# A change to a kernel

A Trainium2 kernel in raw Bass. Each change is traced through the code before it is run; then its result is given, and at the end why.

## The inputs

From the reference program:

~~~python
kernel_name = 'mk_adj_resnorm_d2_adj_r2_18570c'
_drawn_inputs = setup_inputs
def setup_inputs(seed: int=0):
    np.random.seed(seed)
    _w = jnp.asarray
    def _rec_inputs():
        import jax
        import jax.numpy as jnp
        _gk = jax.random.key(seed)
        x = -0.0005207 + 1.001 * jax.random.normal(jax.random.fold_in(_gk, 1), (4096, 128), jnp.float32)
        _a = jax.random.bernoulli(jax.random.fold_in(_gk, 2), 0.00390625, (4096, 4096))
        _a = jnp.logical_or(_a, jnp.swapaxes(_a, -1, -2))
        _a = jnp.logical_or(_a, jnp.eye(4096, dtype=bool))
        _af = _a.astype(jnp.float32)
        _af = _af * jax.random.uniform(jax.random.fold_in(_gk, 3), (4096, 4096), jnp.float32, 0.05, 5.41998)
        adj = _af
        return (x, adj)
    x, adj = _rec_inputs()
    def _L0_gnn_setup():
        import jax, jax.numpy as jnp
        import numpy as np
        N = 4096
        C = 128
        key = jax.random.key(seed)
        k1, k2, k3 = jax.random.split(key, 3)
        x = jax.random.normal(k1, (N, C), dtype=jnp.float32)
        evals = jax.random.uniform(k2, (N,), dtype=jnp.float32)
        evecs = jax.random.normal(k3, (N, N), dtype=jnp.float32)
        t = jnp.ones((1,), dtype=jnp.float32)
        return {'x': x, 'evals': evals, 'evecs': evecs, 't': t}
    _L0_gnn_all = _L0_gnn_setup()
    _L0_gnn_in = {k: v for k, v in _L0_gnn_all.items() if k in ('evals', 't')}
    del _L0_gnn_all
    def _L1_gnn_setup():
        import jax, jax.numpy as jnp
        import numpy as np
        key = jax.random.key(seed)
        k1, k2, k3, k4 = jax.random.split(key, 4)
        N, H = (4096, 128)
        inputs = jax.random.normal(k1, (N, H), dtype=jnp.float32)
        adj = jax.random.uniform(k2, (N, N), dtype=jnp.float32)
        W = jax.random.normal(k3, (H, H), dtype=jnp.float32)
        b = jax.random.normal(k4, (H,), dtype=jnpp.float32) if False else jax.random.normal(k4, (H,), dtype=jnp.float32)
        return {'inputs': inputs, 'adj': adj, 'W': W, 'b': b}
    _L1_gnn_all = _L1_gnn_setup()
    _L1_gnn_in = {k: v for k, v in _L1_gnn_all.items() if k in ('W', 'b')}
    del _L1_gnn_all
    return {'x': x, 'adj': adj, 'L0_gnn_evals': _L0_gnn_in['evals'], 'L0_gnn_t': _L0_gnn_in['t'], 'L1_gnn_W': _L1_gnn_in['W'], 'L1_gnn_b': _L1_gnn_in['b']}
def setup_inputs(seed=0):
    import zlib
    import numpy as np
    out = dict(_drawn_inputs(seed))
    spreads = {}
    factors = {}
    for name, (base, spread) in spreads.items():
        noise = np.random.default_rng([zlib.crc32(name.encode()), seed]).standard_normal(out[name].shape)
        drawn = base * np.exp(spread * noise) if base else spread * noise
        out[name] = jnp.asarray(drawn.astype(out[name].dtype))
    for name, factor in factors.items():
        out[name] = (out[name] * factor).astype(out[name].dtype)
    return out
~~~

## The kernel

This version passes the check below.

~~~python
import concourse.bass as bass
from concourse import mybir
from contextlib import ExitStack
from dataclasses import dataclass
@dataclass(frozen=True)
class Load:
    group: int
    wide: int
    buf: int
@dataclass(frozen=True)
class Step:
    load: int
    last_of_load: bool
    group: int
    unit: int
    half: int
    spectral: bool
    graph: bool
    visit: int
def spectral_then_graph_conv(nc, x, adj, evals, t, W, b, out):
    f32 = mybir.dt.float32
    f32r = mybir.dt.float32r
    ALU = mybir.AluOpType
    ACT = mybir.ActivationFunctionType
    P = 128
    N, C = x.shape
    assert C == P and N % (4 * P) == 0
    R = 4
    CW = 512
    NG = N // (R * P)
    NK = N // CW
    JB = CW // P
    NU = NG // 2
    PAIRS = 2 * NK
    LAST = NG - 1
    RING1 = 4
    RING = 6
    LAG = 3
    AHEAD = 2
    BUFS = 4
    BUFS3 = 6
    EPS = 1e-5
    QP = 32
    QN = P // QP
    RB = CW // QP
    WQ = 2 * CW // QN
    assert NG == NK == 8 and JB == R == QN
    def wides2(g):
        newest = (g - 1) // 2 if g else NU - 1
        known = [u for u in range(NU) if 2 * u + 1 < g and u != newest]
        unknown = [u for u in range(NU) if 2 * u + 1 >= g and u != newest]
        order = []
        while known or unknown:
            if unknown:
                order.append(unknown.pop(0))
            if known:
                order.append(known.pop(0))
        return order + [newest]
    ORDER3 = [(0, 0), (0, 1), (0, 2), (1, 1), (0, 3), (1, 2), (1, 3), (2, 1), (6, 3), (2, 2), (2, 3), (3, 2), (5, 3),
              (3, 3), (4, 2), (4, 3)]
    LOADS2 = [(g, u) for g in range(NG) for u in wides2(g)]
    WORK = []
    for n, (g, u) in enumerate(LOADS2):
        units = (2 * u + 1, 2 * u) if 2 * u + 1 == g else (2 * u, 2 * u + 1)
        for f in units:
            WORK.append((n, f, True, f < g, g))
            if n % NU == NU - 1 and g >= 2 and g % 2 == 0 and f == 2 * u:
                WORK.append((n - NU, g - 1, False, True, g))
    for i, (g, u) in enumerate(ORDER3):
        if i == 4:
            WORK.append((len(LOADS2) - 1, LAST, False, True, NG))
        for f in (2 * u, 2 * u + 1):
            WORK.append((len(LOADS2) + i, f, False, True, NG))
    NL = len(LOADS2) + len(ORDER3)
    LAST_STEP = [2 * max(i for i, w in enumerate(WORK) if w[0] == n) + 1 for n in range(NL)]
    LOADS = []
    END_OF_2 = 2 * max(i for i, w in enumerate(WORK) if w[2]) + 1
    free_at = {u: u - NU for u in range(BUFS)}
    for n, (g, u) in enumerate(LOADS2 + ORDER3):
        if n == len(LOADS2):
            free_at.update({u: END_OF_2 + RING for u in range(BUFS, BUFS3)})
        buf = min(free_at, key=free_at.get)
        LOADS.append(Load(g, u, buf))
        free_at[buf] = LAST_STEP[n]
    STEP = [Step(n, 2 * i + half == LAST_STEP[n], LOADS[n].group, f, half, spectral, graph, visit)
            for i, (n, f, spectral, graph, visit) in enumerate(WORK) for half in range(2)]
    STEPS = len(STEP)
    BEFORE = [next((m for m in range(n - 1, -1, -1) if LOADS[m].buf == LOADS[n].buf), None) for n in range(NL)]
    WHOLE_FROM = NK // 2
    def whole(s):
        st = STEP[s]
        return st.half == 1 and st.unit >= WHOLE_FROM and (st.visit < 3 and st.spectral or st.visit == NG)
    SPLIT = [s for s in range(STEPS) if not whole(s)]
    SPLIT_COUNT = {s: i + 1 for i, s in enumerate(SPLIT)}
    def on_vector(s):
        if STEP[s].visit == NG:
            return SPLIT_COUNT[s] % 10 == 0
        return SPLIT_COUNT[s] % 4 == 0 if STEP[s].visit < 3 else s % 4 == 2
    DVE_LO = [s for s in SPLIT if on_vector(s)]
    POOL_LO = [s for s in SPLIT if not on_vector(s)]
    LO_BY_DVE = {s: i + 1 for i, s in enumerate(DVE_LO)}
    LO_BY_POOL = {s: i + 1 for i, s in enumerate(POOL_LO)}
    LATE_POOL = [q for q in range(PAIRS) if q % 4 == 1]
    LATE_DVE = [q for q in range(PAIRS) if q % 4 != 1]
    FIRST2 = [min(s for s in range(STEPS) if STEP[s].spectral and STEP[s].group == g) for g in range(NG)]
    END2 = [max(s for s in range(STEPS) if STEP[s].spectral and STEP[s].group == g) for g in range(NG)]
    END3 = [max(s for s in range(STEPS) if STEP[s].graph and STEP[s].group == g) for g in range(NG)]
    ENDINGS = sorted(range(NG), key=END3.__getitem__)
    KEPT1_END = max(s for s in range(STEPS) if STEP[s].graph and STEP[s].group == 1 and STEP[s].visit < NG)
    BANK3 = {0: 7, 1: 2, 2: 3, 3: 4, 4: 5, 5: 6, 6: 7, 7: 2}
    LATE3 = {0: 0, 1: 1}
    def bank3(g, visit):
        return LATE3[g] if visit == NG and g in LATE3 else BANK3[g]
    FIRST3 = {}
    for s in range(STEPS):
        if STEP[s].graph:
            FIRST3.setdefault((STEP[s].group, bank3(STEP[s].group, STEP[s].visit)), s)
    FIRST_OF_BANK = set(FIRST3.values())
    POSITIONS = STEPS + LAG + 15
    def since2(p, g):
        return p - (END2[g] + LAG + 1)
    def since3(p, row):
        return p - (END3[ENDINGS[row]] + LAG + 1)
    def landed(n):
        return 16 * QN * sum(1 for m in range(n + 1) if LOADS[m].buf == LOADS[n].buf)
    def slot(s):
        return (s + RING1) % RING
    adj_x = adj.rearrange("(g p r) (k w) -> g k p r w", r=R, p=P, w=CW)
    x_n = x.rearrange("(g p r) c -> g p (r c)", p=P, r=R)
    adj_q = adj.rearrange("(v a e n) (u q w) -> v e u q n a w", v=NU, e=2, n=QP, q=QN, w=WQ)
    x_v = x.rearrange("(u a e h r) c -> u e a h (r c)", u=NU, e=2, h=QP // R, r=R)
    out_v = out.rearrange("(u a e h r) c -> u e a h (r c)", u=NU, e=2, h=QP // R, r=R)
    scratch = out[0:N // P].rearrange("a c -> (a c)")
    deg_by_tile = scratch.rearrange("(g p r) -> p g r", p=P, r=R)
    deg_by_group = scratch.rearrange("(u a e h r) -> u e a h r", u=NU, e=2, h=QP // R, r=R)
    def spread(a, m):
        return a.rearrange("p (i m) -> p m i", m=JB)[:, m]
    ctx = ExitStack()
    with ctx:
        def sb(name, shape, dt=f32):
            return ctx.enter_context(nc.sbuf_tensor(name, shape, dt))
        def sem(name):
            return ctx.enter_context(nc.semaphore(name))
        raw = sb("raw", [P, NK, R, CW])
        hi = sb("hi", [P, RING, 2 * CW], f32r)
        with nc.sbuf_tensor("vt", [P, RING, 2 * CW], f32) as vt:
            pass
        lo = sb("lo", [P, RING, 2 * CW], f32r)
        x_sb = sb("x_sb", [P, NG, R * C])
        with nc.sbuf_tensor("ev_t", [NU, 2 * CW], f32) as ev_t, nc.sbuf_tensor("ev_v", [NU, 2 * CW], f32) as ev_v:
            pass
        with nc.sbuf_tensor("late_raw", [P, BUFS3 - BUFS, 2 * R * CW], f32) as late_raw:
            pass
        s_hi = sb("s_hi", [P, N // P * C], f32r)
        s_lo = sb("s_lo", [P, N // P * C], f32r)
        with nc.sbuf_tensor("xg_hi", [P, 2, R * C], f32r) as xg_hi, \
                nc.sbuf_tensor("xg_lo", [P, 2, R * C], f32r) as xg_lo, \
                nc.sbuf_tensor("spec", [P, 2, 2 * CW], f32) as spec, nc.sbuf_tensor("xn", [P, 2, R * C], f32) as xn, \
                nc.sbuf_tensor("rsum", [P, NG, R * NK], f32) as rsum:
            pass
        p_hi = sb("p_hi", [P, N // P * C], f32r)
        p_lo = sb("p_lo", [P, N // P * C], f32r)
        full = sb("full", [P, NK - WHOLE_FROM, 2 * C])
        stage = sb("stage", [P, 2, CW])
        saves = sb("saves", [P, 2, CW])
        ones = sb("ones", [1, P])
        ident = sb("ident", [P, P])
        w_sb = sb("w_sb", [P, C])
        b_bc = sb("b_bc", [P, C])
        t_bc = sb("t_bc", [P, 1])
        neg_t = sb("neg_t", [P, 1])
        coef = sb("coef", [P, NK, JB])
        rows = sb("rows", [P, NG, R])
        deg = sb("deg", [P, NG, R])
        rdeg_tile = sb("rdeg_tile", [P, NG, R])
        rdeg = sb("rdeg", [P, NG, R])
        stats = sb("stats", [P, 2, R, 6])
        mv = sb("mv", [P, 2, R, 2])
        eps_sb = sb("eps_sb", [P, R])
        mhalf = sb("mhalf", [P, R])
        veps = sb("veps", [P, 2, R])
        rstd = sb("rstd", [P, 2, R])
        neg_mean = sb("neg_mean", [P, 2, R])
        shift = sb("shift", [P, 2, R])
        ps = ctx.enter_context(nc.psum_tensor("ps", [P, 8, CW], f32))
        def load_buffer(n):
            buf = LOADS[n].buf
            if buf >= BUFS:
                return late_raw[:, buf - BUFS, :]
            return raw[:, 2 * buf:2 * buf + 2].rearrange("p k r w -> p (k r w)")
        def acc2(g):
            return ps[:, g % 2, :]
        def acc3(g, visit):
            return ps[:, bank3(g, visit), :]
        raw_in = [sem(f"raw_in{k}") for k in range(NK)]
        block_in = [sem(f"block_in{u}") for u in range(BUFS3)]
        xn_in = [sem("xn_in_even"), sem("xn_in_odd")]
        x_in = [sem("x_in_even"), sem("x_in_odd")]
        w_in, b_in, ev_in, t_in, deg_out, deg_in = map(sem, ("w_in", "b_in", "ev_in", "t_in", "deg_out", "deg_in"))
        stored = sem("stored")
        ident0, ident_ready, mhalf_ready, eps_ready, ones_ready = map(
            sem, ("ident0", "ident_ready", "mhalf_ready", "eps_ready", "ones_ready"))
        negt_ready, ev_turned, evT_done, coef_ready = map(sem, ("negt_ready", "ev_turned", "evT_done", "coef_ready"))
        xhi_ready, x_ready = sem("xhi_ready"), sem("x_ready")
        hi1_ready, lo1_ready, pool_lo1_ready, mm1_done = map(sem, ("hi1_ready", "lo1_ready", "pool_lo1_ready", "mm1_done"))
        spec_out, sT_done, shi_ready, s_ready = map(sem, ("spec_out", "sT_done", "shi_ready", "s_ready"))
        vturned, hi_ready, lo_ready, pool_lo_ready, mm_done = map(
            sem, ("vturned", "hi_ready", "lo_ready", "pool_lo_ready", "mm_done"))
        acc_out, accT_done, h_ready, st2, mv2, ag2, ve2, pw2, rs2, x1_ready = map(
            sem, ("acc_out", "accT_done", "h_ready", "st2", "mv2", "ag2", "ve2", "pw2", "rs2", "x1_ready"))
        x1T_done, x1T_ready, xw_done, phi_ready, p_ready, saved = map(
            sem, ("x1T_done", "x1T_ready", "xw_done", "phi_ready", "p_ready", "saved"))
        deg_s, sum3, sumT_done, tanh_ready, y_ready = map(
            sem, ("deg_s", "sum3", "sumT_done", "tanh_ready", "y_ready"))
        st3, mv3, ag3, ve3, pw3, rs3, out_ready = map(sem, ("st3", "mv3", "ag3", "ve3", "pw3", "rs3", "out_ready"))
        def wait_lo1(eng, q):
            if q in LATE_POOL:
                eng.wait_ge(pool_lo1_ready, LATE_POOL.index(q) + 1)
            else:
                eng.wait_ge(lo1_ready, PAIRS * LAST + LATE_DVE.index(q) + 1)
        def wait_lo(eng, s):
            if on_vector(s):
                eng.wait_ge(lo_ready, LO_BY_DVE[s])
            else:
                eng.wait_ge(pool_lo_ready, LO_BY_POOL[s])
        def wait_slot(eng, s):
            if s >= RING:
                eng.wait_ge(mm_done, s - RING + 1)
            elif slot(s) < RING1:
                eng.wait_ge(mm1_done, PAIRS * LAST + PAIRS - RING1 + slot(s) + 1)
        def wait_buffer(eng, n):
            if LOADS[n].buf >= BUFS and BEFORE[n] is None:
                eng.wait_ge(mm_done, END2[LAST] + 1)
            elif BEFORE[n] is None:
                halves = range(4 * LOADS[n].buf, 4 * LOADS[n].buf + 4)
                wait_lo1(eng, max(q for q in halves if q in LATE_POOL))
                wait_lo1(eng, max(q for q in halves if q in LATE_DVE))
            else:
                eng.wait_ge(vturned, LAST_STEP[BEFORE[n]] + 1)
        def load_quarters(eng, n, quarters):
            ld = LOADS[n]
            for q in quarters:
                eng.dma_start(load_buffer(n)[q * QP:(q + 1) * QP].rearrange("p (a w) -> p a w", w=WQ),
                              adj_q[ld.group // 2, ld.group % 2, ld.wide, q]).then_inc(block_in[ld.buf], 16)
        blk = ctx.enter_context(nc.Block())
        @blk.sync
        def _(sp):
            def load1(src, k, freed=None, count=None):
                if freed is not None:
                    sp.compute_val(src.offset * 4)
                    sp.wait_ge(freed, count)
                sp.dma_start(raw[:, k], src).then_inc(raw_in[k], 16)
            def load_xn(v, par):
                sp.dma_start(xn[:, par, :], x_n[v]).then_inc(xn_in[par], 16)
            def visit1(v, par, v_index):
                for k in range(NK):
                    load1(adj_x[v_index, k], k, lo1_ready, (v - 1) * PAIRS + (2 * k + 2))
                    if k == 3 and par is not None:
                        sp.wait_ge(x_ready, v)
                        load_xn(v_index + 1, par)
            load_xn(0, 0)
            for k in range(NK):
                load1(adj_x[0, k], k)
                if k == 3:
                    load_xn(1, 1)
            with sp.Fori(0, NU - 1) as d:
                visit1(2 * d + 1, 0, 2 * d + 1)
                visit1(2 * d + 2, 1, 2 * d + 2)
            visit1(LAST, None, LAST)
            for n in range(NL):
                wait_buffer(sp, n)
                load_quarters(sp, n, (0, 1))
                g = n // NU
                if n % NU == NU - 1 and g < NG:
                    sp.dma_start(x_sb[:, g, :], x_v[g // 2, g % 2]).then_inc(x_in[g % 2], 16)
                if n == 2 * NU - 1:
                    sp.wait_ge(deg_s, 3)
                    sp.dma_start(deg_by_tile, rdeg_tile[:, :, :]).then_inc(deg_out, 16)
                if n == 3 * NU - 1:
                    sp.wait_ge(deg_out, 16)
                    for h in range(NG):
                        sp.dma_start(rdeg[:, h, :], deg_by_group[h // 2, h % 2]).then_inc(deg_in, 16)
        @blk.gpsimd
        def _(pool):
            nc.gpsimd.memset(ident[:, :], 0.0).then_inc(ident0, 1)
            pool.wait_ge(ident0, 1)
            nc.gpsimd.affine_select(out=ident[:, :], in_=ident[:, :], compare_op=ALU.not_equal, fill=1.0,
                                    base=0, pattern=[[-1, P]], channel_multiplier=1).then_inc(ident_ready, 1)
            nc.gpsimd.memset(mhalf[:, :], -0.5).then_inc(mhalf_ready, 1)
            nc.gpsimd.memset(eps_sb[:, :], EPS).then_inc(eps_ready, 1)
            nc.gpsimd.memset(ones[:, :], 1.0).then_inc(ones_ready, 1)
            pool.wait_ge(mhalf_ready, 1)
            pool.wait_ge(eps_ready, 1)
            for q in LATE_POOL:
                k, h = q // 2, q % 2
                pool.wait_ge(hi1_ready, PAIRS * LAST + (q + 1))
                nc.gpsimd.tensor_tensor(lo[:, q % RING1, :],
                                        raw[:, k, 2 * h:2 * h + 2, :].rearrange("p r n -> p (r n)"),
                                        hi[:, q % RING1, :].bitcast(f32), ALU.subtract).then_inc(pool_lo1_ready, 1)
            def inverse_deviation(par, n, mv_sem, ve_sem, pw_sem, rs_sem):
                pool.wait_ge(mv_sem, n + 1)
                nc.gpsimd.tensor_tensor(veps[:, par, :], mv[:, par, :, 1], eps_sb[:, :], ALU.add).then_inc(ve_sem, 1)
                pool.wait_ge(ve_sem, n + 1)
                nc.gpsimd.tensor_tensor(rstd[:, par, :], veps[:, par, :], mhalf[:, :], ALU.pow).then_inc(pw_sem, 1)
                pool.wait_ge(pw_sem, n + 1)
                nc.gpsimd.tensor_tensor(shift[:, par, :], neg_mean[:, par, :], rstd[:, par, :], ALU.mult)\
                    .then_inc(rs_sem, 1)
            for p in range(POSITIONS):
                if p < STEPS and not whole(p) and not on_vector(p):
                    pool.wait_ge(hi_ready, SPLIT_COUNT[p])
                    nc.gpsimd.tensor_tensor(lo[:, slot(p), :], vt[:, slot(p), :], hi[:, slot(p), :].bitcast(f32),
                                            ALU.subtract).then_inc(pool_lo_ready, 1)
                for g in range(NG):
                    if since2(p, g) == 4:
                        inverse_deviation(g % 2, g, mv2, ve2, pw2, rs2)
                for row in range(NG):
                    if since3(p, row) == 5:
                        inverse_deviation(row % 2, row, mv3, ve3, pw3, rs3)
        @blk.scalar
        def _(act):
            act.dma_start(t_bc[:, :], t.rearrange("(a n) -> a n", a=1).to_broadcast([P, 1])).then_inc(t_in, 16)
            act.dma_start(ev_t[:, :], evals.rearrange("(u w) -> u w", u=NU)).then_inc(ev_in, 16)
            act.dma_start(w_sb[:, :], W).then_inc(w_in, 16)
            act.dma_start(b_bc[:, :], b.rearrange("(a n) -> a n", a=1).to_broadcast([P, C])).then_inc(b_in, 16)
            act.wait_ge(evT_done, 1)
            act.wait_ge(negt_ready, 1)
            nc.scalar.activation(coef[:, :, :].rearrange("p (u e) m -> p u (e m)", e=2),
                                 ps[:, 0, :2 * JB * NU].rearrange("p (c u) -> p u c", u=NU), ACT.Exp,
                                 scale=neg_t[:, 0:1]).then_inc(coef_ready, 1)
            def split_x(count, par):
                act.wait_ge(xn_in[par], 16 * count)
                nc.scalar.activation(xg_hi[:, par, :], xn[:, par, :], ACT.Copy).then_inc(xhi_ready, 1)
            def chunk1(v, k):
                act.wait_ge(raw_in[k], 16 * v + 16)
                for h in range(2):
                    q = 2 * k + h
                    if not (isinstance(v, int) and v == 0 and q < RING1):
                        act.wait_ge(mm1_done, PAIRS * v + (q - RING1 + 1))
                    for r in (2 * h, 2 * h + 1):
                        last = nc.scalar.activation(hi[:, q % RING1, (r % 2) * CW:(r % 2 + 1) * CW],
                                                    raw[:, k, r, :], ACT.Copy,
                                                    accum_out=rsum[:, v, r * NK + k:r * NK + k + 1])
                    last.then_inc(hi1_ready, 1)
            def visit1(v, par, next_count):
                for k in range(NK):
                    chunk1(v, k)
                    if k == NK // 2:
                        split_x(next_count, 1 - par)
            def hi_step(s):
                act.wait_ge(vturned, s + 1)
                if not whole(s):
                    wait_slot(act, s)
                    nc.scalar.activation(hi[:, slot(s), :], vt[:, slot(s), :], ACT.Copy).then_inc(hi_ready, 1)
                more_loads(s)
            def more_loads(s):
                n = STEP[s].load
                if s == LAST_STEP[n] and n in BEFORE:
                    load_quarters(act, BEFORE.index(n), (2, 3))
            split_x(1, 0)
            visit1(0, 0, 1)
            with act.Fori(0, (NG - 2) // 2) as d:
                visit1(2 * d + 1, 1, d + 2)
                visit1(2 * d + 2, 0, d + 2)
            for i in range(NK + 4):
                if i < NK:
                    chunk1(LAST, i)
                if i >= 3 and i % 2 == 1 and i // 2 - 1 < NU:
                    wait_buffer(act, i // 2 - 1)
                    load_quarters(act, i // 2 - 1, (2, 3))
                if 0 <= (k := i - 4) < NK:
                    act.wait_ge(sT_done, k // 2 + 1)
                    if k == 0:
                        act.wait_ge(coef_ready, 1)
                    for jj in range(JB):
                        j = k * JB + jj
                        last = nc.scalar.activation(s_hi[:, j * C:(j + 1) * C], ps[:, k, jj * C:(jj + 1) * C],
                                                    ACT.Copy, scale=coef[:, k, jj:jj + 1])
                    if k >= WHOLE_FROM:
                        for jj in (2, 3):
                            last = nc.scalar.activation(full[:, k - WHOLE_FROM, (jj - 2) * C:(jj - 1) * C],
                                                        ps[:, k, jj * C:(jj + 1) * C], ACT.Copy,
                                                        scale=coef[:, k, jj:jj + 1])
                    last.then_inc(shi_ready, 1)
                if i >= NK + 2:
                    hi_step(i - NK - 2)
            def normalise(src, par, g, n, rs_sem, done):
                act.wait_ge(rs_sem, n + 1)
                for r in range(R):
                    last = nc.scalar.activation(x_sb[:, g, r * C:(r + 1) * C], src[:, r * C:(r + 1) * C], ACT.Identity,
                                                bias=shift[:, par, r:r + 1], scale=rstd[:, par, r:r + 1])
                last.then_inc(done, 1)
            def ending2(g, since):
                if since == 0:
                    act.wait_ge(mm_done, END2[g] + 1)
                    nc.scalar.activation(stage[:, 0, :], acc2(g), ACT.Copy).then_inc(acc_out, 1)
                if since == 7:
                    normalise(acc2(g), g % 2, g, g, rs2, x1_ready)
                if since == 9:
                    act.wait_ge(x1T_done, g + 1)
                    for r in range(R):
                        last = nc.scalar.activation(
                            stage[:, 1, :].rearrange("c (m q h r) -> c r q m h", m=JB, q=QN, r=R)[:, r],
                            acc2(g)[:, r * P:(r + 1) * P].rearrange("c (q m h) -> c q m h", q=QN, m=JB), ACT.Copy)
                    last.then_inc(x1T_ready, 1)
                if since == 11:
                    act.wait_ge(xw_done, g + 1)
                    if g >= WHOLE_FROM:
                        nc.scalar.activation(full[:, g - WHOLE_FROM, :], acc2(g)[:, 2 * C:4 * C], ACT.Copy)
                    nc.scalar.activation(p_hi[:, g * R * C:(g + 1) * R * C], acc2(g), ACT.Copy).then_inc(phi_ready, 1)
                    if g == 0:
                        nc.scalar.activation(saves[:, 0, :], acc3(0, 0), ACT.Copy).then_inc(saved, 1)
            def ending3(row, since):
                g, par = ENDINGS[row], row % 2
                acc = acc3(g, NG)
                if since == 0:
                    act.wait_ge(mm_done, END3[g] + 1)
                    act.wait_ge(xw_done, NG)
                    if row >= 2:
                        act.wait_ge(sumT_done, row - 1)
                    nc.scalar.activation(stage[:, par, :], acc, ACT.Copy).then_inc(sum3, 1)
                if since == 3:
                    act.wait_ge(sumT_done, row + 1)
                    act.wait_ge(deg_in, 16 * NG)
                    for r in range(R):
                        last = nc.scalar.activation(acc[:, r * C:(r + 1) * C], acc[:, r * C:(r + 1) * C], ACT.Tanh,
                                                    scale=rdeg[:, g, r:r + 1])
                    last.then_inc(tanh_ready, 1)
                if since == 9:
                    normalise(acc, par, g, row, rs3, out_ready)
                    act.wait_ge(out_ready, row + 1)
                    act.dma_start(out_v[g // 2, g % 2], x_sb[:, g, :]).then_inc(stored, 16)
            for p in range(AHEAD, POSITIONS):
                if p < STEPS:
                    hi_step(p)
                for g in range(NG):
                    ending2(g, since2(p, g))
                if p == KEPT1_END + LAG + 2:
                    act.wait_ge(mm_done, KEPT1_END + 1)
                    act.wait_ge(xw_done, 2)
                    nc.scalar.activation(saves[:, 1, :], acc3(1, 0), ACT.Copy).then_inc(saved, 1)
                for row in range(NG):
                    ending3(row, since3(p, row))
                if p == END2[LAST] + LAG + 1:
                    for n in range(NL):
                        if LOADS[n].buf >= BUFS and BEFORE[n] is None:
                            wait_buffer(act, n)
                            load_quarters(act, n, (2, 3))
            act.wait_ge(stored, 16 * NG)
        @blk.vector
        def _(dve):
            dve.wait_ge(t_in, 16)
            nc.vector.tensor_scalar(neg_t[:, :], t_bc[:, :], 1e-8, -1.0, ALU.max, ALU.mult).then_inc(negt_ready, 1)
            dve.wait_ge(ev_in, 16)
            for e in range(2):
                last = nc.vector.tensor_copy(
                    ev_v[:, e * CW:(e + 1) * CW].rearrange("u (m q i) -> u q m i", m=JB, q=QN),
                    ev_t[:, :].rearrange("u (q m e i) -> u e q m i", q=QN, m=JB, e=2)[:, e])
            last.then_inc(ev_turned, 1)
            def split_x(v, par):
                dve.wait_ge(xhi_ready, v + 1)
                nc.vector.tensor_tensor(xg_lo[:, par, :], xn[:, par, :], xg_hi[:, par, :].bitcast(f32),
                                        ALU.subtract).then_inc(x_ready, 1)
            def half1(v, k, h):
                q = 2 * k + h
                dve.wait_ge(hi1_ready, PAIRS * v + (q + 1))
                nc.vector.tensor_tensor(lo[:, q % RING1, :],
                                        raw[:, k, 2 * h:2 * h + 2, :].rearrange("p r n -> p (r n)"),
                                        hi[:, q % RING1, :].bitcast(f32), ALU.subtract).then_inc(lo1_ready, 1)
            def visit1(v, par):
                for k in range(NK):
                    half1(v, k, 0)
                    half1(v, k, 1)
                    if k == NK // 2:
                        split_x(v + 1, 1 - par)
            def turn_step(s):
                st = STEP[s]
                if st.half == 0:
                    dve.wait_ge(block_in[LOADS[st.load].buf], landed(st.load))
                wait_slot(dve, s)
                m = 2 * st.half
                nc.vector.transpose(
                    vt[:, slot(s), :].rearrange("p (m a i) -> p m a i", m=2, a=RB),
                    load_buffer(st.load).rearrange("p (a m e i) -> p e m a i", a=RB, m=JB, e=2)
                    [:, st.unit % 2, m:m + 2]).then_inc(vturned, 1)
            def lo_step(s):
                dve.wait_ge(hi_ready, SPLIT_COUNT[s])
                nc.vector.tensor_tensor(lo[:, slot(s), :], vt[:, slot(s), :], hi[:, slot(s), :].bitcast(f32),
                                        ALU.subtract).then_inc(lo_ready, 1)
            split_x(0, 0)
            for k in range(NK):
                half1(0, k, 0)
                half1(0, k, 1)
            split_x(1, 1)
            with dve.Fori(0, (NG - 2) // 2) as d:
                visit1(2 * d + 1, 1)
                visit1(2 * d + 2, 0)
            for i in range(NK + 4):
                for h in range(2):
                    if i < NK and 2 * i + h in LATE_DVE:
                        half1(LAST, i, h)
                if 0 <= (k := i - 2) < NK:
                    dve.wait_ge(mm1_done, PAIRS * LAST + 2 * k + 2)
                    u = k // 2
                    if u >= 2:
                        dve.wait_ge(sT_done, u - 1)
                    for e in range(2):
                        last = nc.vector.tensor_copy(
                            spec[:, u % 2, e * CW:(e + 1) * CW].rearrange("c (m q i) -> c q m i", m=JB, q=QN)
                            [:, 2 * (k % 2):2 * (k % 2) + 2],
                            ps[:, k, :].rearrange("c (q m e i) -> c e q m i", q=2, m=JB, e=2)[:, e])
                    last.then_inc(spec_out, 1)
                if 0 <= (k := i - 4) < NK:
                    dve.wait_ge(shi_ready, k + 1)
                    for jj in range(JB):
                        j = k * JB + jj
                        last = nc.vector.scalar_tensor_tensor(
                            out=s_lo[:, j * C:(j + 1) * C], in0=ps[:, k, jj * C:(jj + 1) * C],
                            scalar=coef[:, k, jj:jj + 1], in1=s_hi[:, j * C:(j + 1) * C].bitcast(f32),
                            op0=ALU.mult, op1=ALU.subtract)
                    last.then_inc(s_ready, 1)
                if i >= NK + 1:
                    turn_step(i - NK - 1)
            turn_step(3)
            assert not (whole(0) or on_vector(0) or whole(1) or on_vector(1))
            def degrees():
                nc.vector.tensor_reduce(rows[:, :, :], rsum[:, :, :].rearrange("p g (r k) -> p (g r) k", k=NK),
                                        mybir.AxisListType.X, ALU.add).then_inc(deg_s, 1)
                dve.wait_ge(deg_s, 1)
                nc.vector.tensor_scalar_add(deg[:, :, :], rows[:, :, :], 1.0).then_inc(deg_s, 1)
                dve.wait_ge(deg_s, 2)
                nc.vector.reciprocal(rdeg_tile[:, :, :], deg[:, :, :]).then_inc(deg_s, 1)
            def row_stats(src, par, st_sem):
                for r in range(R):
                    last = nc.vector.bn_stats(stats[:, par, r, :], src[:, r * C:(r + 1) * C])
                last.then_inc(st_sem, 1)
            def mean_and_var(par, n, st_sem, ag_sem, mv_sem):
                dve.wait_ge(st_sem, n + 1)
                for r in range(R):
                    last = nc.vector.bn_aggr(mv[:, par, r, :], stats[:, par, r, :])
                last.then_inc(ag_sem, 1)
                dve.wait_ge(ag_sem, n + 1)
                nc.vector.tensor_scalar(neg_mean[:, par, :], mv[:, par, :, 0], -1.0, None, ALU.mult).then_inc(mv_sem, 1)
            def ending2(g, since):
                par = g % 2
                if since == 2:
                    dve.wait_ge(accT_done, g + 1)
                    dve.wait_ge(x_in[par], 16 * (g // 2 + 1))
                    nc.vector.tensor_tensor(acc2(g), acc2(g), x_sb[:, g, :], ALU.add).then_inc(h_ready, 1)
                if since == 3:
                    dve.wait_ge(h_ready, g + 1)
                    row_stats(acc2(g), par, st2)
                if since == 4:
                    mean_and_var(par, g, st2, ag2, mv2)
                if since == 12:
                    dve.wait_ge(phi_ready, g + 1)
                    nc.vector.tensor_tensor(p_lo[:, g * R * C:(g + 1) * R * C], acc2(g),
                                            p_hi[:, g * R * C:(g + 1) * R * C].bitcast(f32), ALU.subtract)\
                        .then_inc(p_ready, 1)
            def ending3(row, since):
                g, par = ENDINGS[row], row % 2
                acc = acc3(g, NG)
                if since == 4:
                    dve.wait_ge(tanh_ready, row + 1)
                    nc.vector.tensor_tensor(acc, acc, x_sb[:, g, :], ALU.add).then_inc(y_ready, 1)
                if since == 5:
                    dve.wait_ge(y_ready, row + 1)
                    row_stats(acc, par, st3)
                    mean_and_var(par, row, st3, ag3, mv3)
            for p in range(AHEAD, POSITIONS):
                if p + AHEAD < STEPS:
                    turn_step(p + AHEAD)
                if p < STEPS and not whole(p) and on_vector(p):
                    lo_step(p)
                if p == PAIRS // 2:
                    degrees()
                for g in range(NG):
                    ending2(g, since2(p, g))
                for row in range(NG):
                    ending3(row, since3(p, row))
        @blk.tensor
        def _(pe):
            pe.wait_ge(ident_ready, 1)
            pe.wait_ge(ev_in, 16)
            pe.wait_ge(ev_turned, 1)
            for c in range(2 * JB):
                last = nc.tensor.transpose(ps[:, 0, c * NU:(c + 1) * NU], ev_v[:, c * P:(c + 1) * P], ident[:NU, :NU])
            last.then_inc(evT_done, 1)
            pe.wait_ge(coef_ready, 1)
            def chunk1(v, k, par, first, final):
                for h in range(2):
                    q = 2 * k + h
                    if final:
                        wait_lo1(pe, q)
                    else:
                        pe.wait_ge(lo1_ready, PAIRS * v + (q + 1))
                    for r in (2 * h, 2 * h + 1):
                        xh, xl = (a[:, par, r * C:(r + 1) * C] for a in (xg_hi, xg_lo))
                        ah, al = (a[:, q % RING1, (r % 2) * CW:(r % 2 + 1) * CW] for a in (hi, lo))
                        nc.tensor.matmul(ps[:, k, :], xh, ah, start=first and r == 0, stop=False)
                        nc.tensor.matmul(ps[:, k, :], xh, al, start=False, stop=False)
                        last = nc.tensor.matmul(ps[:, k, :], xl, ah, start=False, stop=final and r == R - 1)
                    last.then_inc(mm1_done, 1)
            def visit1(v, par, first=False):
                pe.wait_ge(x_ready, v + 1)
                for k in range(NK):
                    chunk1(v, k, par, first, False)
            def spectrum(u):
                pe.wait_ge(spec_out, 2 * u + 2)
                for c in range(2 * JB):
                    last = nc.tensor.transpose(ps[:, 2 * u + c // JB, c % JB * C:(c % JB + 1) * C],
                                               spec[:, u % 2, c * P:(c + 1) * P], ident[:, :])
                last.then_inc(sT_done, 1)
            def product(out_t, v_hi, v_lo, j, s, jj, start, stop):
                if whole(s):
                    return nc.tensor.matmul(out_t, full[:, STEP[s].unit - WHOLE_FROM, jj * C:(jj + 1) * C],
                                            vt[:, slot(s), jj * CW:(jj + 1) * CW], start=start, stop=stop)
                vh, vl = (a[:, j * C:(j + 1) * C] for a in (v_hi, v_lo))
                ah, al = (a[:, slot(s), jj * CW:(jj + 1) * CW] for a in (hi, lo))
                nc.tensor.matmul(out_t, vh, ah, start=start, stop=False)
                nc.tensor.matmul(out_t, vh, al, start=False, stop=False)
                return nc.tensor.matmul(out_t, vl, ah, start=False, stop=stop)
            def products(s):
                st = STEP[s]
                g = st.group
                first2 = st.spectral and s == FIRST2[g]
                first3 = s in FIRST_OF_BANK
                carried = st.visit == NG and g in LATE3
                if whole(s):
                    pe.wait_ge(vturned, s + 1)
                else:
                    wait_lo(pe, s)
                if st.spectral and g == 0:
                    pe.wait_ge(s_ready, st.unit + 1)
                if first2 and g >= 2:
                    pe.wait_ge(p_ready, g - 1)
                if st.graph:
                    pe.wait_ge(p_ready, st.unit + 1)
                if first3 and carried:
                    pe.wait_ge(p_ready, NG - 1 + LATE3[g])
                    pe.wait_ge(saved, LATE3[g] + 1)
                    nc.tensor.matmul(acc3(g, NG), ident[:, :], saves[:, LATE3[g], :], start=True, stop=False)
                if first3 and g == 6:
                    pe.wait_ge(saved, 1)
                if first3 and g == LAST:
                    pe.wait_ge(saved, 2)
                for jj in range(2):
                    j = st.unit * JB + 2 * st.half + jj
                    if st.spectral:
                        last = product(acc2(g), s_hi, s_lo, j, s, jj, first2 and jj == 0, s == END2[g] and jj == 1)
                    if st.graph:
                        last = product(acc3(g, st.visit), p_hi, p_lo, j, s, jj,
                                       first3 and not carried and jj == 0, s in (END3[g], KEPT1_END) and jj == 1)
                last.then_inc(mm_done, 1)
            visit1(0, 0, first=True)
            with pe.Fori(0, (NG - 2) // 2) as d:
                visit1(2 * d + 1, 1)
                visit1(2 * d + 2, 0)
            pe.wait_ge(x_ready, NG)
            for k in range(NK):
                chunk1(LAST, k, 1, False, True)
                if k >= 3 and k % 2 == 1:
                    spectrum(k // 2 - 1)
            spectrum(NU - 1)
            def ending2(g, since):
                if since == 1:
                    pe.wait_ge(acc_out, g + 1)
                    for r in range(R):
                        last = nc.tensor.transpose(acc2(g)[:, r * C:(r + 1) * C], spread(stage[:, 0, :], r), ident[:, :])
                    last.then_inc(accT_done, 1)
                if since == 8:
                    pe.wait_ge(x1_ready, g + 1)
                    for r in range(R):
                        last = nc.tensor.transpose(acc2(g)[:, r * P:(r + 1) * P], x_sb[:, g, r * C:(r + 1) * C],
                                                   ident[:, :])
                    last.then_inc(x1T_done, 1)
                if since == 10:
                    pe.wait_ge(x1T_ready, g + 1)
                    for m in range(JB):
                        out_t = acc2(g)[:, m * C:(m + 1) * C]
                        nc.tensor.matmul(out_t, stage[:, 1, m * P:(m + 1) * P], w_sb[:, :], start=True, stop=False)
                        nc.tensor.matmul(out_t, ones[:, :], b_bc[:1, :], start=False, stop=True)
                    nc.tensor.matmul(acc3(g, g), w_sb[:, :], stage[:, 1, :].rearrange("c (m q i) -> c q m i", m=JB, q=QN),
                                     start=g == 0, stop=False)
                    for m in range(JB):
                        last = nc.tensor.matmul(acc3(g, g)[:, m * P:(m + 1) * P], b_bc[:1, :], ones[:, :],
                                                start=False, stop=g == 0 and m == JB - 1)
                    last.then_inc(xw_done, 1)
            def ending3(row, since):
                if since == 1:
                    pe.wait_ge(sum3, row + 1)
                    for r in range(R):
                        last = nc.tensor.transpose(acc3(ENDINGS[row], NG)[:, r * C:(r + 1) * C],
                                                   spread(stage[:, row % 2, :], r), ident[:, :])
                    last.then_inc(sumT_done, 1)
            pe.wait_ge(w_in, 16)
            pe.wait_ge(b_in, 16)
            pe.wait_ge(ones_ready, 1)
            for p in range(AHEAD, POSITIONS):
                if 0 <= p - LAG < STEPS:
                    products(p - LAG)
                for g in range(NG):
                    ending2(g, since2(p, g))
                for row in range(NG):
                    ending3(row, since3(p, row))
_INS = ['x', 'adj', 'L0_gnn_evals', 'L0_gnn_t', 'L1_gnn_W', 'L1_gnn_b']
def kernel(**inputs):
    import numpy as _np
    import concourse.bacc as _bacc
    from concourse import mybir as _mybir
    from concourse.bass_utils import run_bass_kernel_spmd as _run
    nc = _bacc.Bacc("TRN2", target_bir_lowering=False, num_devices=1)
    arrays, args = {}, []
    for name in _INS:
        a = _np.ascontiguousarray(inputs[name])
        arrays[f"in_{name}_dram"] = a
        args.append(nc.dram_tensor(f"in_{name}_dram", a.shape, _mybir.dt.from_np(a.dtype), kind="ExternalInput").ap())
    shape = arrays["in_x_dram"].shape
    args.append(nc.dram_tensor("out_0_dram", shape, _mybir.dt.float32, kind="ExternalOutput").ap())
    spectral_then_graph_conv(nc, *args)
    r = _run(nc, [arrays], core_ids=[0])
    return r.results[0]["out_0_dram"]
~~~

## The check

Each version is built for the chip and then run in the instruction-level simulator with its race detector on. The run must end, and the outputs must be finite and agree with the reference within bounds. A version can fail by a data race, a semaphore race, a deadlock, NaN or inf, wrong values, a read of memory that it has not written, or a refusal by the build. The simulator fills memory that was never written with NaN and refuses most reads of bytes that still belong to an earlier tile.

## Change 1, to the kernel above

~~~diff
--- before.py
+++ after.py
@@ -47,28 +47,34 @@
     assert NG == NK == 8 and JB == R == QN
     def wides2(g):
         newest = (g - 1) // 2 if g else NU - 1
+        own = [g // 2] if g and g % 2 == 0 else []
         known = [u for u in range(NU) if 2 * u + 1 < g and u != newest]
-        unknown = [u for u in range(NU) if 2 * u + 1 >= g and u != newest]
+        unknown = [u for u in range(NU) if 2 * u + 1 >= g and u != newest and u not in own]
         order = []
         while known or unknown:
             if unknown:
                 order.append(unknown.pop(0))
             if known:
                 order.append(known.pop(0))
-        return order + [newest]
-    ORDER3 = [(0, 0), (0, 1), (0, 2), (1, 1), (0, 3), (1, 2), (1, 3), (2, 1), (6, 3), (2, 2), (2, 3), (3, 2), (5, 3),
-              (3, 3), (4, 2), (4, 3)]
+        return order + own + [newest]
+    ORDER3 = [(0, 1), (0, 2), (2, 2), (3, 2), (0, 3), (1, 1), (2, 3), (1, 2), (1, 3), (5, 3), (3, 3), (4, 3)]
     LOADS2 = [(g, u) for g in range(NG) for u in wides2(g)]
+    def own(g):
+        return LOADS2.index((g, g // 2))
     WORK = []
     for n, (g, u) in enumerate(LOADS2):
         units = (2 * u + 1, 2 * u) if 2 * u + 1 == g else (2 * u, 2 * u + 1)
         for f in units:
             WORK.append((n, f, True, f < g, g))
+            if n % NU == NU - 1 and g % 2 == 1 and f == 2 * u + 1:
+                WORK.append((own(g - 1), g - 1, False, True, g))
             if n % NU == NU - 1 and g >= 2 and g % 2 == 0 and f == 2 * u:
-                WORK.append((n - NU, g - 1, False, True, g))
+                WORK.append((own(g - 2), g - 1, False, True, g))
+                WORK.append((own(g - 1), g - 1, False, True, g))
     for i, (g, u) in enumerate(ORDER3):
         if i == 4:
-            WORK.append((len(LOADS2) - 1, LAST, False, True, NG))
+            WORK.append((own(LAST - 1), LAST, False, True, NG))
+            WORK.append((own(LAST), LAST, False, True, NG))
         for f in (2 * u, 2 * u + 1):
             WORK.append((len(LOADS2) + i, f, False, True, NG))
     NL = len(LOADS2) + len(ORDER3)
@@ -106,7 +112,8 @@
     END2 = [max(s for s in range(STEPS) if STEP[s].spectral and STEP[s].group == g) for g in range(NG)]
     END3 = [max(s for s in range(STEPS) if STEP[s].graph and STEP[s].group == g) for g in range(NG)]
     ENDINGS = sorted(range(NG), key=END3.__getitem__)
-    KEPT1_END = max(s for s in range(STEPS) if STEP[s].graph and STEP[s].group == 1 and STEP[s].visit < NG)
+    CARRIED_END = {g: max(s for s in range(STEPS) if STEP[s].graph and STEP[s].group == g and STEP[s].visit < NG)
+                   for g in (0, 1)}
     BANK3 = {0: 7, 1: 2, 2: 3, 3: 4, 4: 5, 5: 6, 6: 7, 7: 2}
     LATE3 = {0: 0, 1: 1}
     def bank3(g, visit):
@@ -115,7 +122,7 @@
     for s in range(STEPS):
         if STEP[s].graph:
             FIRST3.setdefault((STEP[s].group, bank3(STEP[s].group, STEP[s].visit)), s)
-    FIRST_OF_BANK = set(FIRST3.values())
+    FIRST_OF_BANK = {s for (g, bank), s in FIRST3.items() if (g, bank) != (0, BANK3[0])}
     POSITIONS = STEPS + LAG + 15
     def since2(p, g):
         return p - (END2[g] + LAG + 1)
@@ -407,8 +414,6 @@
                     if g >= WHOLE_FROM:
                         nc.scalar.activation(full[:, g - WHOLE_FROM, :], acc2(g)[:, 2 * C:4 * C], ACT.Copy)
                     nc.scalar.activation(p_hi[:, g * R * C:(g + 1) * R * C], acc2(g), ACT.Copy).then_inc(phi_ready, 1)
-                    if g == 0:
-                        nc.scalar.activation(saves[:, 0, :], acc3(0, 0), ACT.Copy).then_inc(saved, 1)
             def ending3(row, since):
                 g, par = ENDINGS[row], row % 2
                 acc = acc3(g, NG)
@@ -434,10 +439,11 @@
                     hi_step(p)
                 for g in range(NG):
                     ending2(g, since2(p, g))
-                if p == KEPT1_END + LAG + 2:
-                    act.wait_ge(mm_done, KEPT1_END + 1)
-                    act.wait_ge(xw_done, 2)
-                    nc.scalar.activation(saves[:, 1, :], acc3(1, 0), ACT.Copy).then_inc(saved, 1)
+                for g in CARRIED_END:
+                    if p == CARRIED_END[g] + LAG + 2:
+                        act.wait_ge(mm_done, CARRIED_END[g] + 1)
+                        act.wait_ge(xw_done, 2)
+                        nc.scalar.activation(saves[:, g, :], acc3(g, 0), ACT.Copy).then_inc(saved, 1)
                 for row in range(NG):
                     ending3(row, since3(p, row))
                 if p == END2[LAST] + LAG + 1:
@@ -649,7 +655,7 @@
                         last = product(acc2(g), s_hi, s_lo, j, s, jj, first2 and jj == 0, s == END2[g] and jj == 1)
                     if st.graph:
                         last = product(acc3(g, st.visit), p_hi, p_lo, j, s, jj,
-                                       first3 and not carried and jj == 0, s in (END3[g], KEPT1_END) and jj == 1)
+                                       first3 and not carried and jj == 0, s in (END3[g], CARRIED_END.get(g)) and jj == 1)
                 last.then_inc(mm_done, 1)
             visit1(0, 0, first=True)
             with pe.Fori(0, (NG - 2) // 2) as d:
@@ -683,7 +689,7 @@
                                      start=g == 0, stop=False)
                     for m in range(JB):
                         last = nc.tensor.matmul(acc3(g, g)[:, m * P:(m + 1) * P], b_bc[:1, :], ones[:, :],
-                                                start=False, stop=g == 0 and m == JB - 1)
+                                                start=False, stop=False)
                     last.then_inc(xw_done, 1)
             def ending3(row, since):
                 if since == 1:
~~~

### Trace

1. Hunks in order.
- `wides2` moves the own wide block of an even group next to last.
- `ORDER3` shrinks from 16 to 12 loads. `own(g)` and new deferred `WORK` entries change load lifetimes, `LAST_STEP` and the buffers.
- `KEPT1_END` becomes `CARRIED_END`, for groups 0 and 1.
- `FIRST_OF_BANK` drops group 0 in bank 7.
- ACT: the save of bank 7 in `ending2` goes; a save loop writes `saves[:, 0]` and `saves[:, 1]`, incrementing `saved`.
- PE: the stop flag uses `CARRIED_END`; the xw group no longer stops for g=0.

2. Coverage. The load orders are g0 [0,1,2,3], g1 [1,2,3,0], g2 [2,3,1,0], g3 [2,0,3,1], g4 [3,0,2,1], g5 [3,0,1,2], g6 [0,1,3,2], g7 [0,1,2,3]. So `own` gives 0, 7, 10, 15, 18, 23, 26, 31. Row g takes units f<g directly. Even rows get g one visit later and g+1 two visits later; odd rows get g at the next visit. Rows 6 and 7 get unit 7 at i=4. The blocks left over are (0,1..3), (1,1..3), (2,2..3), (3,2..3), (4,3), (5,3): exactly the twelve in `ORDER3`, each once. Parity also holds: `own(g-2)` with unit g-1 is 2u+1, and `own(g-1)` for odd g is unit 2u. No term is lost or doubled.

3. Work indices (two steps each). Visit 1: load 7 has w14, load 0 unit 0 is w15, load 7 unit 0 is w16. Visit 2: w23, load 0 unit 1 is w24, load 7 unit 1 is w25, then w26. Visit 7 ends at w73, so E=END2[7]=147. The late extras are w82 and w83. The last index is w99, so STEPS=200.

4. Buffers. Do kept loads leave a buffer in time? Load 0 holds b0 to w24, load 7 holds b1 to w25. Loads 8 and 9 take b2 and b3, load 10 takes b2 (freed w18, needed w21), load 11 takes b3 (w20, needed w23), load 12 takes b0 (w24, needed w27), load 13 takes b1 (w25, needed w29). Middle: load 18 on b1 (w37, w40), 19 on b3 (w39, w42), 20 on b2 (w43, w46), 26 on b0 (w56, w59), 28 on b1 (w62, w65). End: 31 on b1 (w66, w71), 34 on b2 (step 151, step 156), 35 and 36 on b4 and b5. The smallest gap is five steps. SP's thresholds from `wait_buffer` rise in load order, so no earlier-needed load sits behind a later release.

5. Can ACT's quarters 2 and 3 block DVE? DVE stuck in `turn_step(F)` is at position F-2, with turns to F-1 and lo work to F-3 issued. ACT needs only `hi_step(F-5)`, which needs turn F-5 and products through F-11. It proceeds.
For b4 and b5, ACT issues at p=151 after `mm_done` 148; the first need is step 160. `late_raw` overlies `s_hi` and `s_lo`, whose last read is step 147, so that same wait covers the reuse.

6. Buffer counts: a deferred turn waits `landed(load)` again, and the next load of that buffer waits `vturned` for `LAST_STEP`, so the value cannot have moved early. `x_in`: group 2's DMA follows `vturned` 42, while DVE's wait for group 0 is at position 21; group 7's follows turn 133, group 5's wait is at 115. These stay separated.

7. Does a deferred product demand `p_ready` too early? DVE produces it at position END2+16, after `turn_step(END2+18)`, which needs step END2+12 finished. A consumer must therefore be at END2+13 or later. The extras begin at END2+15 in odd and even visits (step 30 after END2[0]=15). Unit 7 is first used at E+17. `ORDER3` entries 0 to 3 reach only unit 5. Group 1's carried start, needing `p_ready` 8, is at E+25; group 0's needs only 7, at E+1=END2[6]+19. No cycle is formed.

8. Bank 7 for row 0. Who clears it? PE's xw at position 29 has `start=g == 0`, covers 512 columns, and precedes products(30) at position 33. Excluding `(0, BANK3[0])` keeps `first3` false there, so the xw sum is not erased. Row 1 instead starts at w16 (step 32) with start true, before its xw at position 47. Other rows likewise begin with direct products. Group 0's stop now comes on step 49, before the read.

9. Saves: `CARRIED_END` is {0:49, 1:51}; ACT reads at positions 54 and 56 after `mm_done` 50 and 52 and `xw_done` 2. Neither bank has another PE write until row 6 (`saved` 1) or row 7 (`saved` 2). The counter matches the dictionary order. The bank collision rule in the Trainium skill's PSUM page forbids two engines in one bank and quadrant together; these waits keep PE out. The reloads into banks 0 and 1 retain `saved` and `p_ready` waits, and key `(0,0)` remains in `FIRST_OF_BANK`.

10. Endings. END3 gives order 6, 7, 0, 2, 1, 5, 3, 4 at E+18, 20, 24, 32, 40, 44, 48, 52. Row bases are four later: E+22, 24, 28, 36, 44, 48, 52, 56. Rows 0 and 1 are two positions apart but use different parities and banks. Rows 0 and 2 share parity and are only six apart. Could row 2 overwrite `mv`, `neg_mean`, `rstd` or `shift` while row 0 uses them?

11. At E+31 ACT runs row 0 first: `normalise` waits `rs3` 1, then ACT waits `out_ready` 1. Only afterwards does row 2 reach since 3 and increment `tanh_ready` to 3. DVE's row 2 add waits that value; its bn_aggr and `neg_mean` follow through `y_ready`. Pool's row 2 waits `mv3` 3. Since Pool's row 0 reads all precede `rs3` 1, every parity buffer is ordered. `stage[:, 0]` at E+28 waits `sumT_done` 1, and row 1's stage waits `xw_done` 8.

12. Is the shorter spacing a deadlock instead? `rs3` 1 comes from Pool position E+27; `sumT_done` 3 from PE position E+29, fed by ACT's E+28. All lie before ACT's E+31 needs. The last ending acts at E+65=212, and POSITIONS is 218.

13. `whole` for w82 and w83 half 1 reads `full[:, 3]`; ACT writes it before `p_hi`, and `p_ready` 8 gates PE. In visits 1 and 2 the extras are non-spectral, hence split. `hi_ready` thresholds are rebuilt from `SPLIT_COUNT`. `KEPT1_END` has no surviving use, and the local `own` list in `wides2` does not hide the later function elsewhere. No SBUF size changes.

14. Forecast: a pass. The riskiest reuse is the parity-0 statistics of rows 0 and 2, six positions apart; it is closed by `act.wait_ge(out_ready, row + 1)` before row 2's tanh. The next is bank 7's accumulation, closed by the changed `FIRST_OF_BANK` and the post-product save.

Verdict before the run: it passes the check (chance of passing: 88 in 100).

### Result

The version passed the check. It also gave the right result on a Trainium2 chip.

## Why change 1 passed

A near version deadlocked:

~~~text
DeadlockException: Deadlock detected!
simulate(): machine quiescent with 23 timeline(s) still parked — deadlock:
  core 0 I-2177: parked on SemWait { wait: SyncWait { sync_type: semaphore, id: 159, ant_name: Some("x1T_done"), wait_mode: sem_ge_imm, wait_value: Some(8), wait_reg: None }, receive_overhead_ns: 8 }
  core 0 I-3308: parked on SemWait { wait: SyncWait { sync_type: semaphore, id: 148, ant_name: Some("mm_done"), wait_mode: sem_ge_imm, wait_value: Some(157), wait_reg: None }, receive_overhead_ns: 7 }
[cut]
~~~

From that version to this one:

~~~diff
--- before.py
+++ after.py
@@ -58,5 +58,5 @@
                 order.append(known.pop(0))
         return order + own + [newest]
-    ORDER3 = [(0, 1), (0, 2), (1, 1), (1, 2), (0, 3), (2, 2), (1, 3), (2, 3), (3, 2), (5, 3), (3, 3), (4, 3)]
+    ORDER3 = [(0, 1), (0, 2), (2, 2), (3, 2), (0, 3), (1, 1), (2, 3), (1, 2), (1, 3), (5, 3), (3, 3), (4, 3)]
     LOADS2 = [(g, u) for g in range(NG) for u in wides2(g)]
     def own(g):
~~~

The fragile point is the first carried step of row 1. `products` makes it wait for `p_ready` 8, because `LATE3` puts row 1 in bank 1, which `acc2(7)` still uses. With E = `END2[LAST]` = 147, DVE gives `p_ready` 8 at position E+16, after `turn_step(E+18)`. That turn needs step E+12 done, so in the code's queue order the consumer must be step E+13 = 160 or later.

In the passing `ORDER3`, row 1 first appears as entry 5, `(1, 1)`: work item 86, step 172, E+25. Row 0, first at step 148, needs only `p_ready` 7, and `END2[6]` is 129.

The near version put `(1, 1)` at entry 2: work item 78, step 156, E+9. PE meets it at position 159, before its own `ending2(7)` transposes of the same position. Those transposes increment `x1T_done` to 8. ACT waits for that value in `ending2(7)` at position 160, and without it ACT never writes the last `p_hi`, so DVE never raises `p_ready`. The message shows the `x1T_done` 8 wait. `mm_done` 157 is likely DVE in `turn_step(162)`, waiting for step 156. The parked PE wait is not in the printed lines. The rule comes from the code; the two printed waits agree with the cycle.

The trace in hindsight. The forecast was right. Step 7 decided it: the consumer "must therefore be at END2+13 or later", and "Group 1's carried start, needing `p_ready` 8, is at E+25". The near version's E+9 breaks exactly that bound. Step 14 ranked the parity-0 statistics and bank 7 as riskiest, while the near run points at the carried start. The pass agrees with the closings of steps 5, 9, 11 and 12 on buffers, saves, parity buffers and position count. The right result on the chip is a separate support for this version. No step rested on left-out lines.

To carry over. When a fixed work order is rearranged so that a late accumulation reuses a PSUM bank, compute the step of its first product. Check that everything producing the awaited semaphore value, including later work on the waiting engine's own queue and slot reuse on the others, can finish before that step.
